# A change to a kernel

A Trainium2 kernel in raw Bass. Each change is traced through the code before it is run; then its result is given, and at the end why.

## The inputs

From the reference program:

~~~python
kernel_name = 'mk_seq_postln_d4_jaxref_r8_ce08e7'
~~~

The reference program's inputs, by name, type and shape:

~~~text
L0_attn_x: float32 [4, 1024, 128]
L0_attn_W_in: float32 [128, 128]
L0_attn_W_router: float32 [4, 128]
L0_attn_W_kv: float32 [256, 128]
L0_attn_W_beta: float32 [128, 128]
L0_attn_b_beta: float32 [4, 32]
L0_attn_W_q: float32 [32, 128]
L0_attn_W_out: float32 [128, 32]
L0_ffn_cn_w1: float32 [128, 128]
L0_ffn_cn_b1: float32 [128]
L0_ffn_cn_w2: float32 [128, 64]
L0_ffn_cn_b2: float32 [64]
L0_ffn_cn_w3: float32 [64, 32]
L0_ffn_cn_b3: float32 [32]
L0_ffn_cn_w4: float32 [32, 1]
L0_ffn_cn_b4: float32 [1]
L0_ffn_gc_w1: float32 [128, 64]
L0_ffn_gc_b1: float32 [64]
L0_ffn_gc_w2: float32 [64, 32]
L0_ffn_gc_b2: float32 [32]
L0_ffn_gc_w3: float32 [32, 1]
L0_ffn_gc_b3: float32 [1]
L0_ffn_adaptive_range: float32 [1]
L1_attn_pre_norm_w: float32 [128]
L1_attn_conv_w: float32 [128, 1, 4]
L1_attn_conv_b: float32 [128]
L1_attn_w_a: float32 [128, 128]
L1_attn_w_i: float32 [128, 128]
L1_attn_w_v: float32 [128, 128]
L1_attn_out_proj_w: float32 [128, 128]
L1_attn_decay_bias: float32 [128]
L1_attn_ffn_norm_w: float32 [128]
L1_attn_w_gate_up: float32 [1024, 128]
L1_attn_w_down: float32 [128, 512]
L1_ffn_weights: float32 [128, 128]
L1_ffn_scale: float32 [128]
L1_ffn_bias: float32 [128]
L2_attn_W_in: float32 [128, 136]
L2_attn_b_in: float32 [136]
L2_attn_W_g: float32 [136, 8]
L2_attn_b_g: float32 [8]
L2_attn_W_out: float32 [136, 128]
L2_attn_b_out: float32 [128]
L2_ffn_w_gate: float32 [352, 128]
L2_ffn_w_up: float32 [352, 128]
L2_ffn_w_down: float32 [128, 352]
L3_attn_ln1_w: float32 [2, 128]
L3_attn_ln2_w: float32 [2, 128]
L3_attn_x_maa: float32 [2, 128]
L3_attn_w_maa: float32 [2, 128]
L3_attn_k_maa: float32 [2, 128]
L3_attn_v_maa: float32 [2, 128]
L3_attn_r_maa: float32 [2, 128]
L3_attn_g_maa: float32 [2, 128]
L3_attn_tm_w1: float32 [2, 128, 160]
L3_attn_tm_w2: float32 [2, 5, 32, 128]
L3_attn_td_w1: float32 [2, 128, 64]
L3_attn_td_w2: float32 [2, 64, 128]
L3_attn_time_decay: float32 [2, 2, 64]
L3_attn_time_first: float32 [2, 2, 64]
L3_attn_Wr: float32 [2, 128, 128]
L3_attn_Wk: float32 [2, 128, 128]
L3_attn_Wv: float32 [2, 128, 128]
L3_attn_Wo: float32 [2, 128, 128]
L3_attn_Wg: float32 [2, 128, 128]
L3_attn_gn_w: float32 [2, 128]
L3_attn_gn_b: float32 [2, 128]
L3_attn_ck_maa: float32 [2, 128]
L3_attn_cr_maa: float32 [2, 128]
L3_attn_cWk: float32 [2, 128, 384]
L3_attn_cWv: float32 [2, 384, 128]
L3_attn_cWr: float32 [2, 128, 128]
L3_attn_ln_out_w: float32 [128]
L3_ffn_Wqkv: float32 [6, 128, 3072]
L3_ffn_q_scale: float32 [6, 64]
L3_ffn_k_scale: float32 [6, 64]
L3_ffn_Wo: float32 [6, 1024, 128]
L3_ffn_ln_g: float32 [6, 128]
L3_ffn_ln_b: float32 [6, 128]
L3_ffn_W1: float32 [6, 128, 682]
L3_ffn_b1: float32 [6, 682]
L3_ffn_W2: float32 [6, 341, 128]
L3_ffn_b2: float32 [6, 128]
~~~

## The kernel

This version passes the check below. Parts that the changes do not touch are left out, as marked.

~~~python
from contextlib import ExitStack
import numpy as np
import concourse.bass as bass
import concourse.mybir as mybir
F32 = mybir.dt.float32
U32 = mybir.dt.uint32
ALU = mybir.AluOpType
ACT = mybir.ActivationFunctionType
AX = mybir.AxisListType.X
P = 128
BATCH, SEQ = 4, 1024
TOK = BATCH * SEQ
TILE = 512
TILES = TOK // TILE
# ... lines 15 to 18 left out
        self.at = {}
# ... lines 20 to 22 left out
class Engine:
# ... lines 24 to 32 left out
    def name_last(self, *label):
        key = (self.layer, *label)
        assert key not in self.found.at, key
        self.found.at[key] = (self.layer, self.name, tuple(self.loops), self.n)
    def did(self, label=None):
        self.n += 1
        if label is not None:
            self.name_last(*(label if isinstance(label, tuple) else (label,)))
        return self.sems[self.layer, self.name], 1
    def loaded(self, label=None):
        self.n += 15
        return self.did(label)[0], 16
    def last(self):
        return self._value(self.layer, self.name, tuple(self.loops), self.n, 0, None)
    def after(self, *label, back=0, of=None, layer=None):
        key = (layer or self.layer, *label)
        if self.known is None:
            return self.sems[layer or self.layer, self.name], 1
        return self._value(*self.known.at[key], back, of)
    def _value(self, layer, name, loops, n, back, of):
# ... lines 53 to 60 left out
        for loop in loops:
            per, turns = self.known.per[layer, name, loop]
# ... lines 63 to 67 left out
    def turns(self, loop, count, also=()):
        return _Turns(self, loop, count, also)
    def everything(self, layer):
        if self.known is None:
# ... lines 72 to 78 left out
        at = self.fori.__enter__()
# ... lines 80 to 87 left out
            e.n = base + per * self.count
            del e.loops[self.loop]
def tok(t):
    return slice(t * TILE, (t + 1) * TILE)
# ... lines 92 to 103 stand in the diff
QBLK, HID = 16, 352
LAYERS = ["cells", "coupling", "recurrence", "binary", "scan", "fp4", "rwkv", "entry", "local", "exit"]
def constants():
    c = {}
    i = np.arange(P)
    c["ident"] = np.eye(P)
    c["mean"] = np.full((P, P), 1.0 / P)
    c["block32"] = (i[:, None] // 32 == i[None] // 32) * 1.0
    c["negblock32"] = -c["block32"]
# ... lines 113 to 129 left out
    at, n = {}, 0
    for name, a in parts.items():
        at[name] = (n, a.shape[1], a.shape[0])
# ... lines 133 to 144 left out
def layouts(i):
# ... lines 146 to 170 left out
    w["binary"] = {"w": i["L1_ffn_weights"].T, "scale": col(i["L1_ffn_scale"]), "bias": col(i["L1_ffn_bias"])}
# ... lines 172 to 178 left out
class Ring:
# ... lines 180 to 182 left out
    def restart(self, phase="", per_turn=None):
        self.phase, self.per_turn, self.filled, self.drained = phase, per_turn, 0, 0
class Core:
    def __init__(self, nc, ctx, ins, out, places, known, found, layers):
        self.nc, self.ins, self.out, self.layers = nc, ins, out, layers
        self.sems = {(a, e): ctx.enter_context(nc.semaphore(f"{a}_{e}_done"))
                     for a in ["setup", *LAYERS] for e in ("tensor", "scalar", "vector", "pool", "sync")}
        self.sems.update({(a, e): ctx.enter_context(nc.semaphore(f"{a}_{e}_landed"))
                          for a in ("entry", "local", "exit") for e in STREAMS})
        self.sems["setup", "sync_steps"] = ctx.enter_context(nc.semaphore("sync_steps"))
# ... lines 193 to 199 stand in the diff
        self.w_at = {k: at for k, (at, _) in places.items()}
        self.dram = ins
        self.wbuf = [sb("weights_even", [P, max(self.wsize[k] for k in LAYERS[0:7:2])]),
                     sb("weights_odd", [P, max(self.wsize[k] for k in [*LAYERS[1:7:2], "ffn"])])]
        self.small = sb("small", [P, 2048])
        self.small2 = sb("small2", [P, 512])
        self.half = ctx.enter_context(nc.sbuf_tensor("constants_bf16", [P, P + 2 * 4 * 64], mybir.dt.bfloat16))
        self.heads = sb("heads", [P, 160])
        ps = ctx.enter_context(nc.psum_tensor("banks", [P, BANKS, TILE], F32))
        self.bank = [ps[:, n, :] for n in range(BANKS)]
        self.to_act = Ring("to_act", self.bank[0:4])
        self.to_dve = Ring("to_dve", self.bank[4:8])
        self.work = Work(self.bank[0:3])
    def c(self, name):
        at, n, rows = self.const_at[name]
        return self.const[0:rows, at:at + n]
    def w(self, layer, name, a=0, n=None):
        at, m, rows = self.w_at[layer][name]
        buf = self.wbuf[LAYERS.index(layer) % 2]
        return buf[0:rows, at + a:at + (m if n is None else a + n)]
    def fill(self, e, ring, implied=False):
        k, n = ring.filled, len(ring.banks)
        ring.filled += 1
# ... lines 223 to 235 left out
    def product(self, e, ring, pairs, rows=P, cols=TILE, implied=False):
        bank, label = self.fill(e, ring, implied)
        for n, (w, x) in enumerate(pairs):
            mm = self.nc.tensor.matmul(bank[0:rows, 0:cols], w, x, start=n == 0, stop=n == len(pairs) - 1)
        mm.then_inc(*e.did(label))
    def norm_pe(self, e, tag, src, sq, ready, centre=True, mean="mean"):
# ... lines 242 to 248 left out
    def norm_act(self, e, tag, src, sq, ready, eps, centre=True):
# ... lines 250 to 264 left out
    def norm_dve(self, e, tag, src, sq, dst, ready, scale=None, centre=True):
# ... lines 266 to 272 left out
        for t in range(TILES):
            e.eng.wait_ge(*e.after(tag, "rstd", t))
            if scale is None:
                self.nc.vector.tensor_tensor(dst[:, tok(t)], src[:, tok(t)], sq[:, tok(t)], ALU.mult).then_inc(
                    *e.did((tag, "x", t)))
            else:
                self.nc.vector.scalar_tensor_tensor(dst[:, tok(t)], src[:, tok(t)], scale, sq[:, tok(t)],
# ... lines 280 to 282 left out
    def begin(self, e, layer, bias=0):
        before = "setup" if layer == self.layers[0] else self.layers[self.layers.index(layer) - 1]
        for sem, n in e.everything(before):
# ... lines 286 to 289 left out
            e.eng.wait_ge(*e.after("weights"))
def add_product(core, e, t, dst, x):
    bank, label = core.drain(e, core.to_dve)
    core.nc.vector.tensor_tensor(dst[:, tok(t)], x[:, tok(t)], bank, ALU.add).then_inc(*e.did(label))
# ... lines 294 to 311 stand in the diff
def seqtile(t):
    return t // 2, slice((t % 2) * TILE, (t % 2 + 1) * TILE)
def cells_tensor(core, e):
# ... lines 315 to 319 left out
    for t in range(TILES):
        pe.wait_ge(*e.after("xp", t))
    def per_sequence(weight):
        for h in range(2):
            bank, label = core.fill(e, core.to_dve)
            for b in range(BATCH):
                mm = nc.tensor.matmul(bank[32 * b:32 * b + 32, :], weight,
                                      u["xp"][:, b * SEQ + h * TILE:b * SEQ + (h + 1) * TILE],
                                      start=True, stop=True)
            mm.then_inc(*e.did(label))
    for n in range(BLK):
        per_sequence(w("wk", 32 * n, 32))
    for n in range(BLK):
        per_sequence(w("router32", 32 * n, 32))
    per_sequence(w("wq"))
# ... lines 335 to 411 stand in the diff
        core.product(e, core.to_dve, [(w("router32"), u["xp"][:, tok(t)])])
    for t in range(TILES):
        pe.wait_ge(*e.after("oexp", t))
        core.product(e, core.to_dve, [(core.c("sumn"), u["ex"][:, tok(t)])])
    for t in range(TILES):
        pe.wait_ge(*e.after("gated", t))
        core.product(e, core.to_dve, [(w("wout"), u["sq"][:, tok(t)])])
    core.norm_pe(e, "ln", core.b[1], core.b[2], ("y",))
    e.leave()
def cells_scalar(core, e):
    nc, act, u = core.nc, e.eng, cells_buffers(core)
    G = STEPS // 4
    core.begin(e, "cells", bias=256)
    for t in range(TILES):
        bank, label = core.drain(e, core.to_act)
        nc.scalar.activation(u["xp"][:, tok(t)], bank, ACT.Silu).then_inc(*e.did(label))
        core.found.at[("cells", "xp", t)] = core.found.at[("cells", *label)]
    for t in range(TILES):
        b, time = t // 2, t
        act.wait_ge(*e.after("k", t))
        nc.scalar.activation(u["tmp"][:, tok(t)], u["kn"][:, tok(t)], ACT.Square).then_inc(*e.did(("ksq", t)))
    for t in range(TILES):
# ... lines 434 to 472 stand in the diff
        act.wait_ge(*e.after("oshift", t))
        nc.scalar.activation(u["ex"][:, tok(t)], u["ex"][:, tok(t)], ACT.Exp).then_inc(*e.did(("oexp", t)))
    core.norm_act(e, "ln", core.b[1], core.b[2], ("y",), "eps5")
# ... lines 476 to 482 stand in the diff
    dve.wait_ge(*e.last())
    nc.vector.tensor_tensor(rest, bias, core.half[:, 0:TILE], ALU.subtract).then_inc(*e.did())
    dve.wait_ge(*e.last())
    nc.vector.tensor_copy(core.half[32:64, 0:TILE], rest[32:64]).then_inc(*e.did())
    nc.vector.tensor_copy(core.half[64:P, 0:TILE], rest[64:P]).then_inc(*e.did())
    dve.wait_ge(*e.last())
    nc.vector.tensor_tensor(rest[64:P], rest[64:P], core.half[64:P, 0:TILE], ALU.subtract).then_inc(*e.did())
    dve.wait_ge(*e.last())
    nc.vector.tensor_copy(core.half[64:P, 0:TILE], rest[64:P]).then_inc(*e.did())
    nc.vector.memset(core.half[:, TILE:TILE + P], 0.0).then_inc(*e.did())
# ... lines 493 to 499 stand in the diff
        core.found.at[("cells", "k", t)] = core.found.at[("cells", *label)]
    for t in range(TILES):
        bank, label = core.drain(e, core.to_dve)
        nc.vector.tensor_copy(u["lg"][:, tok(t)], bank).then_inc(*e.did(label))
    for h in range(2):
        bank, label = core.drain(e, core.to_dve)
        qd = u["qd"][:, 0:TOK].rearrange("p (t b) -> p t b", b=BATCH)[:, h * TILE:(h + 1) * TILE, :]
        tt(qd, bank.unsqueeze(2).broadcast_to([P, TILE, BATCH]),
           core.c("own_seq").unsqueeze(1).broadcast_to([P, TILE, BATCH]), ALU.mult).then_inc(*e.did(label))
    chain = lambda: dve.wait_ge(*e.last())
    lg = u["lg"][:, 0:TOK].rearrange("p (n t) -> p n t", n=BLK)
    ex = u["ex"][:, 0:TOK].rearrange("p (n t) -> p n t", n=BLK)
    wt = u["wt"][:, 0:TOK].rearrange("p (n t) -> p n t", n=BLK)
    row = [u["sq"][:, n * SEQ:(n + 1) * SEQ] for n in range(BLK)]
    chain()
    for n in range(BLK):
        first = True
        for m in [m for m in range(BLK) if m != n]:
            op = ALU.is_ge if m < n else ALU.is_gt
            tt(row[0] if first else row[1], lg[:, m, :], lg[:, n, :], op).then_inc(*e.did())
            chain()
            if not first:
                tt(row[0], row[0], row[1], ALU.add).then_inc(*e.did())
                chain()
            first = False
# ... lines 525 to 532 left out
    for t in range(TILES):
        dve.wait_ge(*e.after("knorm", t))
        nc.vector.tensor_scalar(u["tmp"][:, tok(t)], u["tmp"][:, tok(t)], 1e-6, None, ALU.add).then_inc(*e.did())
# ... lines 536 to 538 left out
        tt(u["kn"][:, tok(t)], u["kn"][:, tok(t)], u["tmp"][:, tok(t)], ALU.mult).then_inc(*e.did())
    dve.wait_ge(*e.after("lexp"))
    for a, b_, c_ in ((0, ex[:, 0, :], ex[:, 1, :]), (1, ex[:, 2, :], ex[:, 3, :])):
# ... lines 542 to 546 left out
    tt(wt, wt, ex, ALU.mult).then_inc(*e.did())
    chain()
    tt(wt, wt, row[0].unsqueeze(1).broadcast_to([P, BLK, SEQ]), ALU.mult).then_inc(*e.did())
    chain()
    tt(row[1], wt[:, 0, :], wt[:, 1, :], ALU.add).then_inc(*e.did())
    tt(row[2], wt[:, 2, :], wt[:, 3, :], ALU.add).then_inc(*e.did())
# ... lines 553 to 556 left out
    chain()
    tt(wt, wt, row[1].unsqueeze(1).broadcast_to([P, BLK, SEQ]), ALU.mult).then_inc(*e.did())
    chain()
# ... lines 560 to 668 stand in the diff
        for n in range(1, BLK):
            bank, label = core.drain(e, core.to_dve)
            chain()
            tt(u["lg"][:, tok(t)], u["lg"][:, tok(t)], bank, ALU.max).then_inc(*e.did(label))
        bank, label = core.drain(e, core.to_dve)
        chain()
        tt(u["ex"][:, tok(t)], bank, u["lg"][:, tok(t)], ALU.subtract).then_inc(*e.did(label))
        core.found.at[("cells", "oshift", t)] = core.found.at[("cells", *label)]
    for t in range(TILES):
        bank, label = core.drain(e, core.to_dve)
        nc.vector.reciprocal(u["lg"][:, tok(t)], bank).then_inc(*e.did(label))
    for t in range(TILES):
        sq = u["sq"][:, tok(t)]
        dve.wait_ge(*e.after("osig", t))
        tt(u["tmp"][:, tok(t)], u["tmp"][:, tok(t)], sq, ALU.mult).then_inc(*e.did())
        tt(u["lg"][:, tok(t)], u["lg"][:, tok(t)], sq, ALU.mult).then_inc(*e.did())
        chain()
        tt(u["tmp"][:, tok(t)], u["tmp"][:, tok(t)], u["lg"][:, tok(t)], ALU.mult).then_inc(*e.did())
        chain()
        tt(sq, u["tmp"][:, tok(t)], u["ex"][:, tok(t)], ALU.mult).then_inc(*e.did(("gated", t)))
# ... lines 689 to 692 left out
def cells_pool(core, e):
    nc, pool, u = core.nc, e.eng, cells_buffers(core)
    core.begin(e, "cells", bias=256)
    full = lambda a: a.rearrange("p (n i) -> p n i", n=BLK)
# ... lines 697 to 710 stand in the diff
            if s == HALF_STEPS:
# ... lines 712 to 725 stand in the diff
    pe, b, sm = e.eng, core.b, core.small
    w = lambda *a: core.w("coupling", *a)
    core.begin(e, "coupling")
# ... lines 729 to 756 left out
        bank, label = core.drain(e, core.to_act)
# ... lines 758 to 772 left out
def coupling_vector(core, e):
    nc, dve, b, sm = core.nc, e.eng, core.b, core.small
    w = lambda *a: core.w("coupling", *a)
    chain = lambda: dve.wait_ge(*e.last())
# ... lines 777 to 787 left out
    for c in range(CYCLES):
        src = b[5] if c else core.x
# ... lines 790 to 843 left out
        bank, label = core.drain(e, core.to_act)
# ... lines 845 to 849 left out
        bank, label = core.drain(e, core.to_act)
# ... lines 851 to 868 left out
    tt, ts, stt = nc.vector.tensor_tensor, nc.vector.tensor_scalar, nc.vector.scalar_tensor_tensor
    w = lambda *a: core.w("recurrence", *a)
    chain = lambda: dve.wait_ge(*e.last())
# ... lines 872 to 876 left out
        at = s * SEQ
# ... lines 878 to 897 left out
        bank, label = core.drain(e, core.to_dve)
# ... lines 899 to 942 left out
        bank, label = core.drain(e, core.to_dve)
# ... lines 944 to 947 left out
        bank, label = core.drain(e, core.to_dve)
# ... lines 949 to 979 left out
    chain = lambda: dve.wait_ge(*e.last())
# ... lines 981 to 985 left out
        bank, label = core.drain(e, core.to_dve)
# ... lines 987 to 1017 left out
        bank, label = core.drain(e, core.to_act)
        nc.scalar.activation(b[0][:, tok(t)], bank, ACT.Identity, bias=w("bin_e")).then_inc(*e.did(label))
        bank, label = core.drain(e, core.to_act)
# ... lines 1021 to 1023 left out
        bank, label = core.drain(e, core.to_act)
# ... lines 1025 to 1031 left out
    chain = lambda: dve.wait_ge(*e.last())
# ... lines 1033 to 1043 left out
        bank, label = core.drain(e, core.to_dve)
# ... lines 1045 to 1050 left out
SLOT = 2048
def round_fp4(core, e, tag, mag, sign, out, other, n, weights_of_sign=True):
    nc, sm = core.nc, core.small
    tt, ts, stt = nc.vector.tensor_tensor, nc.vector.tensor_scalar, nc.vector.scalar_tensor_tensor
    chain = lambda: e.eng.wait_ge(*e.last())
# ... lines 1056 to 1058 left out
    spread = lambda a: a.unsqueeze(2).broadcast_to([P, k, QBLK])
# ... lines 1060 to 1086 left out
def fp4_buffers(core):
    b = core.b
    half = lambda a, g: a[:, g % 2 * SLOT:g % 2 * SLOT + SLOT]
# ... lines 1090 to 1095 left out
WCOLS = [("gate", 0), ("up", 3 * P), ("down", 6 * P)]
WTOT = 6 * P + HID
def fp4_tensor(core, e):
    nc, pe, u = core.nc, e.eng, fp4_buffers(core)
    ident = core.c("ident")
    core.begin(e, "fp4")
    for t in range(TILES):
        bank, label = core.fill(e, core.to_act)
        for j in range(4):
            a = t * TILE + j * P
            mm = nc.tensor.transpose(bank[:, j * P:(j + 1) * P], core.x[:, a:a + P], ident)
        mm.then_inc(*e.did(label))
    pe.wait_ge(*e.after("wq"))
    for n in range(2):
        bank, label = core.fill(e, core.to_dve)
        for k, (a, m) in enumerate(KC):
            mm = nc.tensor.transpose(bank[:, a:a + m], u["wq"][0:m, WCOLS[n][1] + k * P:WCOLS[n][1] + (k + 1) * P],
                                     ident[0:m, 0:m])
        mm.then_inc(*e.did(label))
    bank, label = core.fill(e, core.to_dve)
    for k, (a, m) in enumerate(KC):
        mm = nc.tensor.transpose(bank[0:m, k * P:(k + 1) * P], u["wq"][:, 6 * P + a:6 * P + a + m], ident)
    mm.then_inc(*e.did(label))
    for g in range(4):
        pe.wait_ge(*e.after("xq", g))
        for t in (2 * g, 2 * g + 1):
            bank, label = core.fill(e, core.to_dve)
            for j in range(4):
                mm = nc.tensor.transpose(bank[:, j * P:(j + 1) * P],
# ... lines 1125 to 1133 left out
    for g in range(TILES):
# ... lines 1135 to 1137 left out
        for k, (a, m) in enumerate(KC):
            bank, label = core.fill(e, core.to_act)
            for j in range(4):
                mm = nc.tensor.transpose(bank[0:m, j * P:(j + 1) * P], u["q"](g)[:, j * HID + a:j * HID + a + m], ident)
# ... lines 1142 to 1150 left out
    for w, at, n in [("gate", 0, 3 * P), ("up", 3 * P, 3 * P), ("down", 6 * P, HID)]:
# ... lines 1152 to 1155 left out
        bank, label = core.drain(e, core.to_act)
# ... lines 1157 to 1188 left out
def fp4_vector(core, e):
# ... lines 1190 to 1193 left out
    for g in range(4):
        cut = slice(g * SEQ, (g + 1) * SEQ)
# ... lines 1196 to 1198 left out
        bank, label = core.drain(e, core.to_dve)
# ... lines 1200 to 1207 left out
        bank, label = core.drain(e, core.to_dve)
# ... lines 1209 to 1218 left out
        bank, label = core.drain(e, core.to_dve)
# ... lines 1220 to 1232 left out
RL, HS, WC = 2, 64, 16
# ... lines 1234 to 1252 left out
def rwkv_tensor(core, e):
    nc, pe, b, sm = core.nc, e.eng, core.b, core.small
    w = lambda r, name, *a: core.w("rwkv", f"{r}{name}", *a)
    ident = core.c("ident")
    core.begin(e, "rwkv")
    for r in range(RL):
# ... lines 1259 to 1275 left out
        for d in range(WC):
            for t in range(TILES):
                pe.wait_ge(*e.after(f"{r}pair", d, t))
                n = (TILE // WC) * (WC - d)
                src = b[7][:, tok(t)] if d == 0 else b[7][:, tok(t)].rearrange("p (c s) -> p c s", s=WC)[:, :, d:WC]
                core.product(e, core.to_dve, [(core.c("block64"), src)], cols=n)
        for s in range(BATCH):
# ... lines 1283 to 1293 left out
            S = b[6 + s % 2]
            for half in range(2):
                bank, label = core.fill(e, core.to_dve)
                for c in range(32 * half, 32 * half + 32):
# ... lines 1298 to 1301 left out
                    for h in range(2):
                        rows = slice(64 * h, 64 * h + 64)
                        mm = nc.tensor.matmul(bank[rows, (c % 32) * WC:(c % 32 + 1) * WC],
# ... lines 1305 to 1323 left out
def rwkv_scalar(core, e):
# ... lines 1325 to 1329 left out
    for r in range(RL):
# ... lines 1331 to 1368 left out
        for s in range(BATCH):
            for j in range(8):
# ... lines 1371 to 1379 left out
                for half in range(2):
                    bank, label = core.drain(e, core.to_act)
                    src = bank.rearrange("p (c v) -> p c v", v=P)
                    dst = b[6 + s % 2][:, (j * 8 + half * 4) * HS:(j * 8 + half * 4 + 4) * HS].rearrange(
# ... lines 1384 to 1400 left out
def rwkv_vector(core, e):
    nc, dve, b, sm = core.nc, e.eng, core.b, core.small
    tt, ts, stt = nc.vector.tensor_tensor, nc.vector.tensor_scalar, nc.vector.scalar_tensor_tensor
    w = lambda r, name, *a: core.w("rwkv", f"{r}{name}", *a)
    alias = lambda new, label: e.found.at.__setitem__(("rwkv", *new), e.found.at[("rwkv", *label)])
    chain = lambda: dve.wait_ge(*e.last())
# ... lines 1407 to 1418 left out
    for r in range(RL):
# ... lines 1420 to 1439 left out
        C, X, R, K, V, OUT, T = b[0], b[6], b[2], b[3], b[4], b[1], b[7]
# ... lines 1441 to 1578 left out
DEPTH, HEADS, HEAD, WIN = 6, 16, 64, 32
GROUPS = HEADS // 4
SUBS = TILE // P
HALVES = SEQ // TILE
QUARTERS, QTOK = 4, SEQ // 4
# ... lines 1584 to 1586 left out
MASKED = -1e25
# ... lines 1588 to 1592 left out
    half = np.arange(0, HEAD, 2, dtype=f)
# ... lines 1594 to 1604 left out
    first = np.where(seen & (k >= WIN), 0, MASKED)
    spread = (np.arange(P)[:, None] // 32 == np.arange(32)[None] // 8) * 1.0
# ... lines 1607 to 1619 left out
        for side, at in (("a", 0), ("gate", INNER)):
            w["b1" + side] = rows_of(col(g("b1")[at:at + INNER]))
        out["ffn"].append(w)
        half = lambda k, u: np.tile(col(g(k)[32 * u:32 * u + 32]), (4, 1))
# ... lines 1624 to 1631 left out
        self.banks, self.filled = banks, 0
# ... lines 1633 to 1647 left out
def local_buffers(core):
    b = core.b
    cut = lambda a, at, n: a[:, at:at + n]
    units = lambda a, n: a.rearrange("p (g u t) -> p g u t", u=2, t=n)
    even = core.wbuf[0]
    return dict(
        Z=b[8], Q=[units(cut(b[1], n * 2048, 2048), QTOK) for n in range(2)],
        K=[units(cut(a, 0, 2304), WIN + QTOK) for a in (b[2], b[0])],
# ... lines 1656 to 1663 left out
        sq=[cut(a, 3328, TILE) for a in (b[2], b[0])] + [cut(even, 3584 + n * TILE, TILE) for n in range(2)],
# ... lines 1665 to 1677 left out
def ffn_w(core, name, a=0, n=None):
    at, m, rows = core.w_at["ffn"][name]
# ... lines 1680 to 1690 left out
    st = core.streams(e)
# ... lines 1692 to 1738 left out
        src = scratch.rearrange("(g r) t -> r g t", r=4)[r].unsqueeze(0).broadcast_to([32, GROUPS, QTOK])
# ... lines 1740 to 1747 left out
    st = core.streams(e)
# ... lines 1749 to 1790 left out
    st = core.streams(e)
# ... lines 1792 to 1803 left out
class LocalTensor:
    def __init__(self, core, e):
        self.core, self.e, self.nc, self.pe, self.u = core, e, core.nc, e.eng, local_buffers(core)
        core.work.filled = 0
# ... lines 1808 to 1819 left out
        bank = self.core.work.fill(e, f, name, g)
# ... lines 1821 to 1826 left out
        bank = self.core.work.fill(e, f, name, "sums")
# ... lines 1828 to 1830 left out
                mm = self.nc.tensor.matmul(bank[32 * g:32 * g + 32, 0:QTOK], self.core.c("spread"),
                                           u["sq"][g][:, n * QTOK:(n + 1) * QTOK], start=n == 0, stop=n == 1,
                                           skip_group_check=True)
        mm.then_inc(*e.did(("filled", f, name, "sums")))
    def score_masks(self, f, jj):
        e, pe, u, nc, core = self.e, self.pe, self.u, self.nc, self.core
# ... lines 1837 to 1842 left out
        for bank in u["score_banks"]:
# ... lines 1844 to 1846 left out
    def score(self, f, jj, win):
        e, u = self.e, self.u
        place = [bank.rearrange("p (g w k) -> p g w k", g=2, k=2 * WIN) for bank in u["score_banks"]]
        Q, K = u["Q"][f % 2], u["K"][f % 2]
        at = jj * P + win * WIN
# ... lines 1852 to 1867 left out
        at = (2 * f + jj) * P + win * WIN
# ... lines 1869 to 1875 left out
        bank = u["value_banks"][win % 2]
# ... lines 1877 to 1893 left out
                    mm = self.nc.tensor.matmul(u["out_bank"][32 * win:32 * win + 32, jj * P:(jj + 1) * P],
                                               u["probT"][jj][:, 4 * g + win, n, :],
                                               u["slots"][(k + n - 1) % SLOTS][:, g * P:(g + 1) * P],
                                               start=(n, g) == (0 if k else 1, 0), stop=(n, g) == terms[-1],
                                               skip_group_check=True)
# ... lines 1899 to 1903 left out
            mm = self.nc.tensor.transpose(u["out_bank"][:, (2 + n) * P:(3 + n) * P], u["attention"][:, n * P:(n + 1) * P],
                                          self.core.c("ident"))
# ... lines 1906 to 1908 left out
        bank = self.core.work.fill(e, "mean", h)
# ... lines 1910 to 1917 left out
        bank = self.core.work.fill(e, "variance", h)
# ... lines 1919 to 1926 left out
        for side, at in (("gate", INNER + a), ("a", a)):
# ... lines 1928 to 1932 left out
        bank = self.core.work.fill(e, "down", h)
# ... lines 1934 to 1979 left out
    for name, at, m in (("ident", 0, P), ("mask", P, n), ("mask_first", P + n, n)):
# ... lines 1981 to 2067 left out
        self.core, self.e, self.nc, self.act, self.u = core, e, core.nc, e.eng, local_buffers(core)
# ... lines 2069 to 2173 left out
        self.core, self.e, self.nc, self.dve, self.u = core, e, core.nc, e.eng, local_buffers(core)
    def chain(self):
        self.dve.wait_ge(*self.e.last())
    def rope(self, f, name, g):
        e, dve, u, n = self.e, self.dve, self.u, NAMES.index(name)
        p, a, bank = 4 * n + g, (f + 1) % QUARTERS, self.core.work.place(e, f, name, g)
# ... lines 2180 to 2186 left out
        at = slice(a * QTOK, (a + 1) * QTOK)
# ... lines 2188 to 2209 left out
        for b, bank in enumerate(banks):
            self.nc.vector.tensor_reduce(top[:, 8 * b:8 * b + 8], bank, AX, ALU.max).then_inc(*e.did())
        self.chain()
        for b, bank in enumerate(banks):
# ... lines 2214 to 2511 left out
~~~

## The check

Each version is built for the chip and then run in the instruction-level simulator with its race detector on. The run must end, and the outputs must be finite and agree with the reference within bounds. A version can fail by a data race, a semaphore race, a deadlock, NaN or inf, wrong values, a read of memory that it has not written, or a refusal by the build. The simulator fills memory that was never written with NaN and refuses most reads of bytes that still belong to an earlier tile.

## Change 1, to the kernel above

~~~diff
--- before.py
+++ after.py
@@ -92,12 +92,9 @@
 def seq(b):
     return slice(b * SEQ, (b + 1) * SEQ)
 BLK, NST = 4, 32
-STEPS = 32
-PARTS = 1
+STEPS = 64
 HALF_STEPS = STEPS // 2
 CELL_TURNS = SEQ // STEPS
-NB = BLK // PARTS
-HALF = NB * NST
 FFN = 512
 CHUNK = 64
 SD = 8
@@ -193,7 +190,7 @@
         self.known, self.found = known, found
         sb = lambda name, shape: ctx.enter_context(nc.sbuf_tensor(name, shape, F32))
         self.x = sb("hidden", [P, TOK])
-        self.b = [sb(f"big{n}", [P, TOK + (BATCH * STEPS if n == 0 else 0)]) for n in range(9)]
+        self.b = [sb(f"big{n}", [P, TOK + int(n == 1)]) for n in range(9)]
         self.const_at, n = columns(constants())
         self.const = sb("constants_on_chip", [P, n])
         self.wsize = {k: n for k, (_, n) in places.items()}
@@ -294,18 +291,17 @@
     e.found.at[(e.layer, "y", t)] = e.found.at[(e.layer, *label)]
 def cells_buffers(core):
     b = core.b
-    st = core.b[7]
-    cut = lambda a, n: st[:, a:a + n]
+    cut = lambda a, n: b[7][:, a:a + n]
+    by_step = lambda a: cut(a, BLK * STEPS).rearrange("p (n s) -> p n s", n=BLK)
     return dict(
-        xp=b[0], kn=b[1], wt=b[2], knext=b[3], qd=b[4], lg=b[5], ex=b[6], tmp=b[7], sq=b[8],
-        xrep=b[5].rearrange("p (s c) -> p s c", c=P), beta=b[6].rearrange("p (s c) -> p s c", c=P),
-        kn_c=cut(0, 128).rearrange("p (n s) -> p n s", n=4), w_c=cut(128, 128).rearrange("p (n s) -> p n s", n=4),
-        om_c=cut(256, 128).rearrange("p (n s) -> p n s", n=4), qd_c=cut(384, 128),
-        S=[cut(512, 128), cut(640, 128)], aS=cut(768, 128), bS=cut(896, 128), kT=cut(1024, 128),
-        kS=[cut(1664, 128), cut(1792, 128)],
-        **{k: cut(at, 128).rearrange("p (n s) -> p n s", n=4) for k, at in (("kw_c", 1920), ("ko_c", 2048), ("knext_c", 2176))},
-        outer=cut(1152, 128), arg=cut(1280, 128), T=cut(1408, 128), wT=cut(1536, 128),
-        out_bank=[core.bank[4], core.bank[7]],
+        xp=b[0], kn=b[1], wt=b[2], v=b[3], qd=b[4], lg=b[5], ex=b[6], tmp=b[7], sq=b[8], beta=b[5],
+        own=b[6].rearrange("p (s c) -> p s c", c=P),
+        S=[cut(0, 128), cut(128, 128)], aS=cut(256, 128), bS=cut(384, 128), kT=cut(512, 128),
+        kS=[cut(640, 128), cut(768, 128)], qd_c=cut(896, BATCH * STEPS), vb=[cut(1152, 256), cut(1408, 256)],
+        kn_c=by_step(2048), w_c=by_step(2304), om_c=by_step(2560), knext_c=by_step(2816), kw_c=by_step(3072),
+        ko_c=by_step(3328),
+        step_bank=core.bank[0:2], outer=core.bank[2][:, 0:128], wT=core.bank[2][:, 128:256],
+        arg=core.bank[3][:, 0:128], T=core.bank[3][:, 128:256], out_bank=[core.bank[4], core.bank[7]],
     )
 def half_steps(h):
     return slice(h * HALF_STEPS, (h + 1) * HALF_STEPS)
@@ -335,77 +331,64 @@
     for t in range(TILES):
         pe.wait_ge(*e.after("ksq", t))
         core.product(e, core.to_act, [(core.c("block32"), u["tmp"][:, tok(t)])])
-    G = STEPS // 4
-    logit_bank = [core.bank[5], core.bank[6]]
-    def values(s, label):
-        for h in range(PARTS):
-            mm = nc.tensor.matmul(core.bank[s % 2 * 2 + h][:, 0:HALF], u["xrep"][:, s, :], w("wv", h * HALF, HALF),
-                                  start=True, stop=False, skip_group_check=True)
-        mm.then_inc(*e.did(label))
-    def logits(g, m):
-        bank = logit_bank[g % 2]
-        if m == 0:
-            nc.tensor.matmul(bank, core.half[:, TILE:TILE + P], core.half[:, 0:TILE], start=True, stop=False,
-                             skip_group_check=True)
-        return nc.tensor.matmul(bank[:, m * P:(m + 1) * P], u["xrep"][:, 4 * g + m, :], w("wbeta"),
-                                start=False, stop=m == 3, skip_group_check=True)
-    pe.wait_ge(*e.after("staged"))
-    pe.wait_ge(*e.after("lexp"))
-    for g in range(G):
-        pe.wait_ge(*e.after("xrep0", g))
+    for k in range(core.to_act.filled - 4, core.to_act.filled):
+        pe.wait_ge(*e.after("drained", "to_act", core.to_act.phase, k))
+    def all_tokens(bank, weight, g, start):
+        for m in range(4):
+            for b in range(BATCH):
+                at = b * SEQ + (4 * g + m) * HALF_STEPS
+                mm = nc.tensor.matmul(bank[32 * b:32 * b + 32, m * P:(m + 1) * P], u["xp"][:, at:at + HALF_STEPS], weight,
+                                      start=start, stop=True, skip_group_check=True)
+        return mm
+    for g in range(TILES):
         if g >= 2:
-            pe.wait_ge(*e.after("beta0", g - 2))
-        for m in range(4):
-            mm = logits(g, m)
-        mm.then_inc(*e.did(("logits0", g)))
-    pe.wait_ge(*e.after("beta0", G - 1))
-    pe.wait_ge(*e.after("coefficients"))
-    values(0, ("v0",))
+            pe.wait_ge(*e.after("v_kept", g - 2))
+        all_tokens(core.bank[g % 2], w("wv"), g, True).then_inc(*e.did(("v_all", g)))
+    for g in range(TILES):
+        if g >= 2:
+            pe.wait_ge(*e.after("beta_kept", g - 2))
+        bank = core.bank[2 + g % 2]
+        nc.tensor.matmul(bank, core.half[:, TILE:TILE + P], core.half[:, 0:TILE], start=True, stop=False,
+                         skip_group_check=True)
+        all_tokens(bank, w("wbeta"), g, False).then_inc(*e.did(("beta_all", g)))
+    def value_and_beta(s, label):
+        nc.tensor.matmul(u["step_bank"][s % 2][:, 0:2 * P], u["own"][:, s % HALF_STEPS, :], u["vb"][s // HALF_STEPS], start=True, stop=False, skip_group_check=True).then_inc(*e.did(label))
     def read_out(s, label):
         bank, c = u["out_bank"][s // HALF_STEPS], s % HALF_STEPS * BATCH
         nc.tensor.matmul(bank[:, c:c + BATCH], u["S"][(s + 1) % 2], u["qd_c"][:, s * BATCH:(s + 1) * BATCH],
                          start=True, stop=True, skip_group_check=True).then_inc(*e.did(label))
-    with e.turns("time", SEQ // STEPS):
+    pe.wait_ge(*e.after("vb_first"))
+    pe.wait_ge(*e.after("own"))
+    pe.wait_ge(*e.after("coefficients"))
+    value_and_beta(0, "v_first")
+    with e.turns("time", CELL_TURNS):
         for s in range(STEPS):
-            at = lambda x, h: x[:, h * HALF:(h + 1) * HALF]
-            pe.wait_ge(*(e.after("kS", s - 1) if s else e.after("kS", STEPS - 1, back=1)))
-            for h in range(PARTS):
-                nc.tensor.matmul(core.bank[s % 2 * 2 + h][:, 0:HALF], core.c("negblock32"),
-                                 at(u["kS"][(s - 1) % 2], h), start=False, stop=False, skip_group_check=True)
-            for h in range(PARTS):
-                pe.wait_ge(*(e.after("kT", s - 1, h) if s else e.after("kT", STEPS - 1, h, back=1)))
-                nc.tensor.matmul(core.bank[s % 2 * 2 + h][:, 0:HALF], core.c("negblock32"),
-                                 at(u["kT"], h), start=False, stop=True,
-                                 skip_group_check=True).then_inc(*e.did(("delta", s, h)))
-            if s > 0:
-                pe.wait_ge(*e.after("S", s - 1, PARTS - 1))
-            else:
-                pe.wait_ge(*e.after("S", STEPS - 1, PARTS - 1, back=1))
+            before, back = (s - 1) % STEPS, {} if s else {"back": 1}
+            bank = u["step_bank"][s % 2][:, 0:P]
+            pe.wait_ge(*e.after("kS", before, **back))
+            pe.wait_ge(*e.after("bS", s, **back))
+            nc.tensor.matmul(bank, core.c("negblock32"), u["kS"][before % 2], start=False, stop=False, skip_group_check=True)
+            pe.wait_ge(*e.after("kT", before, **back))
+            nc.tensor.matmul(bank, core.c("negblock32"), u["kT"], start=False, stop=True,
+                             skip_group_check=True).then_inc(*e.did(("delta", s)))
+            pe.wait_ge(*e.after("S", before, **back))
             if s == 1:
                 pe.wait_ge(*e.after("qd_c", 0, back=1))
                 pe.wait_ge(*e.after("out", 0, back=1))
             if s == HALF_STEPS + 1:
                 pe.wait_ge(*e.after("qd_c", 1))
                 pe.wait_ge(*e.after("out", 1))
-            read_out((s - 1) % STEPS, ("Sq", (s - 1) % STEPS))
-            if s >= 1:
-                pe.wait_ge(*e.after("outer", s - 1, PARTS - 1))
-            else:
-                pe.wait_ge(*e.after("outer", STEPS - 1, PARTS - 1, back=1))
-            if (s + 1) % 4 == 0:
-                pe.wait_ge(*(e.after("xrep", (s + 1) // 4, back=1) if s + 1 < STEPS else e.after("xrep", 0)))
-            values((s + 1) % STEPS, ("v", (s + 1) % STEPS))
-            g, m = (s // 4 - 1) % G, s % 4
-            if m == 0:
-                pe.wait_ge(*e.after("xrep", g, back=int(s < 4)))
-                pe.wait_ge(*e.after("beta", (g - 2) % G, back=int(s < 8)))
-            mm = logits(g, m)
-            if m == 3:
-                mm.then_inc(*e.did(("logits", g)))
-    pe.wait_ge(*e.after("S", STEPS - 1, PARTS - 1))
+            read_out(before, ("Sq", before))
+            pe.wait_ge(*e.after("outer", before, **back))
+            if s + 1 == HALF_STEPS:
+                pe.wait_ge(*e.after("vb", 1))
+            if s + 1 == STEPS:
+                pe.wait_ge(*e.after("vb", 0))
+            value_and_beta((s + 1) % STEPS, ("v", (s + 1) % STEPS))
+    pe.wait_ge(*e.after("S", STEPS - 1))
     read_out(STEPS - 1, "Sq_last")
-    for label in [("beta", G - 1), ("out_last",)]:
-        pe.wait_ge(*e.after(*label))
+    pe.wait_ge(*e.after("bS", 0))
+    pe.wait_ge(*e.after("out_last"))
     for t in range(TILES):
         for n in range(BLK):
             core.product(e, core.to_dve, [(w("router128", P * n, P), u["xp"][:, tok(t)])])
@@ -434,39 +417,65 @@
         bank, label = core.drain(e, core.to_act)
         nc.scalar.activation(u["tmp"][:, tok(t)], bank, ACT.Sqrt).then_inc(*e.did(label))
         core.found.at[("cells", "knorm", t)] = core.found.at[("cells", *label)]
+    for g in range(TILES):
+        act.wait_ge(*e.after("v_all", g))
+        nc.scalar.activation(u["v"][:, tok(g)], core.bank[g % 2], ACT.Copy).then_inc(*e.did(("v_kept", g)))
     act.wait_ge(*e.after("lmax"))
     nc.scalar.activation(u["ex"][:, 0:TOK], u["lg"][:, 0:TOK], ACT.Exp).then_inc(*e.did("lexp"))
+    for g in range(TILES):
+        act.wait_ge(*e.after("beta_all", g))
+        if g == 0:
+            act.wait_ge(*e.after("lexp"))
+        nc.scalar.activation(u["beta"][:, tok(g)], core.bank[2 + g % 2], ACT.Sigmoid).then_inc(*e.did(("beta_kept", g)))
     act.wait_ge(*e.after("staged"))
-    def repeat_x(g, start, label, turn=None):
-        src = u["xp"][:, start:start + TOK].rearrange("p (b t) -> p t b", b=BATCH)
-        src = src[:, 0:4, :] if turn is None else src[:, bass.ds(turn * STEPS, 4), :]
-        nc.scalar.activation(u["xrep"][:, 4 * g:4 * g + 4, :].rearrange("p s (b j) -> p s b j", b=BATCH),
-                             src.unsqueeze(3).broadcast_to([P, 4, BATCH, 32]), ACT.Copy).then_inc(*e.did(label))
-    for g in range(G):
-        repeat_x(g, 4 * g, ("xrep0", g))
-    for g in range(G):
-        act.wait_ge(*e.after("logits0", g))
-        nc.scalar.activation(u["beta"][:, 4 * g:4 * g + 4, :].rearrange("p s c -> p (s c)"),
-                             core.bank[5 + g % 2], ACT.Sigmoid).then_inc(*e.did(("beta0", g)))
+    def copy(dst, src, label=None):
+        nc.scalar.activation(dst, src, ACT.Copy).then_inc(*e.did(label))
+    def copy_steps(dst, name, h, start, label):
+        last = {"knext_c": 1}.get(dst, 0)
+        src = u[name][:, last:TOK + last].rearrange("p (n t) -> p n t", n=BLK)
+        copy(u[dst][:, :, half_steps(h)], src[:, :, bass.ds(start, HALF_STEPS)], label)
+    def copy_tile(name, h, start, label):
+        at = {"v": 0, "beta": P}[name]
+        copy(u["vb"][h][:, at:at + P], u[name][:, bass.ds(start, P)], label)
+    def keep_out(h, at, label):
+        out = u["sq"][:, 0:TOK].rearrange("p (b t) -> p b t", b=BATCH)[:, :, at]
+        copy(out, u["out_bank"][h][:, 0:HALF_STEPS * BATCH].rearrange("p (t b) -> p b t", b=BATCH), label)
+    ident = core.c("ident").rearrange("p (b s) -> p s b", b=BATCH).unsqueeze(3).broadcast_to([P, HALF_STEPS, BATCH, 32])
+    copy(u["own"].rearrange("p s (b j) -> p s b j", b=BATCH), ident, "own")
+    act.wait_ge(*e.after("beta_kept", TILES - 1))
+    copy(u["vb"][0][:, 0:P], u["v"][:, 0:P])
+    copy(u["vb"][0][:, P:2 * P], u["beta"][:, 0:P], "vb_first")
+    act.wait_ge(*e.after("coefficients"))
     nc.scalar.preload_act_table(ACT.Sigmoid)
-    with e.turns("time", SEQ // STEPS) as turn:
+    with e.turns("time", CELL_TURNS) as turn:
+        after, earlier_turn = ((turn + 1) % CELL_TURNS) * STEPS, ((turn + CELL_TURNS - 1) % CELL_TURNS) * STEPS
         for s in range(STEPS):
-            for h in range(PARTS):
-                act.wait_ge(*e.after("arg", s, h))
-                if s % 4 == 3 and h == PARTS - 1:
-                    act.wait_ge(*(e.after("v", s)))
-                nc.scalar.activation(u["T"][:, h * HALF:(h + 1) * HALF], u["arg"][:, h * HALF:(h + 1) * HALF],
-                                     ACT.Tanh).then_inc(*e.did(("T", s, h)))
-            if s % 4 == 3:
-                g = s // 4
-                repeat_x(g, STEPS + 4 * g, ("xrep", g), turn)
-            if s % 4 == 0:
-                g = (s // 4 - 2) % G
-                act.wait_ge(*e.after("bS", 4 * g + 3, back=int(s < 8)))
-                act.wait_ge(*e.after("logits", g, back=int(s < 4)))
-                nc.scalar.activation(u["beta"][:, 4 * g:4 * g + 4, :].rearrange("p s c -> p (s c)"),
-                                     core.bank[5 + g % 2], ACT.Sigmoid).then_inc(*e.did(("beta", g)))
+            act.wait_ge(*e.after("arg", s))
+            nc.scalar.activation(u["T"], u["arg"], ACT.Tanh).then_inc(*e.did(("T", s)))
+            h = 0 if s >= HALF_STEPS else 1
+            start = after if h == 0 else turn * STEPS + HALF_STEPS
+            chore = s % HALF_STEPS
+            if chore == 2:
+                copy_steps("w_c", "wt", h, start, ("w_c", h))
+            if chore == 3:
+                copy_steps("knext_c", "kn", h, start, ("knext_c", h))
+            if chore == 4:
+                copy_steps("kn_c", "kn", h, start, ("kn_c", h))
+            if chore == 5:
+                act.wait_ge(*e.after("Sq", HALF_STEPS - 1 if h == 0 else STEPS - 1))
+                copy(u["qd_c"][:, h * P:(h + 1) * P], u["qd"][:, bass.ds(start * BATCH, P)], ("qd_c", h))
+            if chore == 6:
+                done = turn * STEPS if h == 0 else earlier_turn + HALF_STEPS
+                keep_out(h, bass.ds(done, HALF_STEPS), ("out", h))
+            if chore == 7:
+                act.wait_ge(*e.after("v", HALF_STEPS - 1 if h == 0 else STEPS - 1, **({"back": 1} if h else {})))
+                copy_tile("v", h, start * BATCH, None)
+            if chore == 8:
+                copy_tile("beta", h, start * BATCH, ("vb", h))
+    act.wait_ge(*e.after("Sq_last"))
+    keep_out(1, slice(SEQ - HALF_STEPS, SEQ), "out_last")
     act.wait_ge(*e.after("out_last"))
+    act.wait_ge(*e.after("bS", 0))
     for t in range(TILES):
         nc.scalar.activation(u["tmp"][:, tok(t)], u["sq"][:, tok(t)], ACT.Sigmoid).then_inc(*e.did(("osig", t)))
     for t in range(TILES):
@@ -476,7 +485,7 @@
     e.leave()
 def cells_vector(core, e):
     nc, dve, u = core.nc, e.eng, cells_buffers(core)
-    tt, G = nc.vector.tensor_tensor, STEPS // 4
+    tt = nc.vector.tensor_tensor
     core.begin(e, "cells", bias=512)
     bias, rest = core.w("cells", "bbeta"), core.small[:, 0:TILE]
     nc.vector.tensor_copy(core.half[:, 0:TILE], bias).then_inc(*e.did())
@@ -493,7 +502,6 @@
     dve.wait_ge(*e.last())
     for row in (0, 32, 64):
         nc.vector.memset(core.half[row:row + 1, TILE:TILE + P], 1.0).then_inc(*e.did())
-    nc.vector.memset(u["xp"][:, TOK:], 0.0).then_inc(*e.did("xp_pad"))
     for t in range(TILES):
         bank, label = core.drain(e, core.to_dve)
         nc.vector.tensor_copy(u["kn"][:, tok(t)], bank).then_inc(*e.did(label))
@@ -560,109 +568,60 @@
     nc.vector.memset(u["tmp"][:, 0:2048], 0.0).then_inc(*e.did("staged"))
     chain()
     kn = u["kn"][:, 0:TOK].rearrange("p (n t) -> p n t", n=BLK)
-    knext = u["knext"].rearrange("p (n t) -> p n t", n=BLK)
-    nc.vector.tensor_copy(knext[:, :, 0:SEQ - 1], kn[:, :, 1:SEQ]).then_inc(*e.did())
-    nc.vector.memset(knext[:, :, SEQ - 1:SEQ], 0.0).then_inc(*e.did("knext"))
+    nc.vector.memset(u["kn"][:, TOK:], 0.0).then_inc(*e.did())
     for bank in u["out_bank"]:
         nc.vector.memset(bank[:, 0:HALF_STEPS * BATCH], 0.0).then_inc(*e.did())
     chain()
-    def copy_key(h, at):
-        nc.vector.tensor_copy(u["kn_c"][:, :, half_steps(h)], kn[:, :, at]).then_inc(*e.did())
-    def copy_weight(h, at):
-        nc.vector.tensor_copy(u["w_c"][:, :, half_steps(h)], wt[:, :, at]).then_inc(*e.did())
     def rest_of_weight(h, label):
-        chain()
         nc.vector.tensor_scalar(u["om_c"][:, :, half_steps(h)], u["w_c"][:, :, half_steps(h)], -1.0, 1.0, ALU.mult,
                                 ALU.add).then_inc(*e.did(label))
-    def copy_next_key(h, at, label):
-        nc.vector.tensor_copy(u["knext_c"][:, :, half_steps(h)], knext[:, :, at]).then_inc(*e.did(label))
     def weigh_next_key(h):
-        chain()
         tt(u["kw_c"][:, :, half_steps(h)], u["knext_c"][:, :, half_steps(h)], u["w_c"][:, :, half_steps(h)],
            ALU.mult).then_inc(*e.did())
-    def copy_query(h, start, label):
-        n = HALF_STEPS * BATCH
-        nc.vector.tensor_scalar(u["qd_c"][:, h * n:(h + 1) * n], u["qd"][:, bass.ds(start, n)], 1.0, None,
-                                ALU.mult).then_inc(*e.did(label))
-    def keep_out(h, at, label):
-        out = u["sq"][:, 0:TOK].rearrange("p (b t) -> p b t", b=BATCH)[:, :, at]
-        bank = u["out_bank"][h][:, 0:HALF_STEPS * BATCH]
-        nc.vector.tensor_scalar(out, bank.rearrange("p (t b) -> p b t", b=BATCH), 1.0, None, ALU.mult).then_inc(
-            *e.did(label))
-    copy_key(0, half_steps(0))
-    copy_weight(0, half_steps(0))
+    nc.vector.tensor_copy(u["kn_c"][:, :, half_steps(0)], kn[:, :, half_steps(0)]).then_inc(*e.did())
+    nc.vector.tensor_copy(u["w_c"][:, :, half_steps(0)], wt[:, :, half_steps(0)]).then_inc(*e.did())
+    nc.vector.tensor_copy(u["knext_c"][:, :, half_steps(0)], kn[:, :, 1:HALF_STEPS + 1]).then_inc(*e.did())
+    nc.vector.tensor_copy(u["qd_c"][:, 0:P], u["qd"][:, 0:P]).then_inc(*e.did())
+    chain()
     rest_of_weight(0, None)
-    copy_next_key(0, half_steps(0), "keys_first")
     weigh_next_key(0)
-    copy_query(0, 0, "coefficients")
-    dve.wait_ge(*e.after("beta0", G - 1))
-    chain()
-    def spread(v, s, h):
-        return v[:, NB * h:NB * h + NB, s].unsqueeze(2).broadcast_to([P, NB, NST])
-    cut = lambda a, h: a[:, h * HALF:(h + 1) * HALF].rearrange("p (n i) -> p n i", n=NB)
-    with e.turns("time", CELL_TURNS) as turn:
-        after, back_one = ((turn + 1) % CELL_TURNS) * STEPS, ((turn + CELL_TURNS - 1) % CELL_TURNS) * STEPS
-        first, second = bass.ds(after, HALF_STEPS), bass.ds(turn * STEPS + HALF_STEPS, HALF_STEPS)
+    e.name_last("coefficients")
+    chain()
+    def spread(v, s):
+        return v[:, :, s].unsqueeze(2).broadcast_to([P, BLK, NST])
+    cut = lambda a: a.rearrange("p (n i) -> p n i", n=BLK)
+    with e.turns("time", CELL_TURNS):
         for s in range(STEPS):
-            S, new = u["S"][s % 2], u["S"][(s + 1) % 2]
-            for h in range(PARTS):
-                dve.wait_ge(*e.after("delta", s, h))
-                bank = core.bank[s % 2 * 2 + h][:, 0:HALF].rearrange("p (n i) -> p n i", n=NB)
-                tt(cut(u["outer"], h), bank, spread(u["kn_c"], s, h), ALU.mult).then_inc(*e.did(("outer", s, h)))
-            for h in range(PARTS):
-                dve.wait_ge(*e.after("outer", s, h))
-                tt(cut(u["arg"], h), cut(u["outer"], h), cut(u["bS"], h), ALU.add).then_inc(*e.did(("arg", s, h)))
-            if s == 1:
-                copy_key(1, second)
-            if s == 2:
-                copy_weight(1, second)
-            if s == 3:
-                rest_of_weight(1, ("om_c", 1))
-            if s == 4:
-                copy_next_key(1, second, ("knext_c", 1))
-            if s == 5:
-                weigh_next_key(1)
-            if s == 6:
-                dve.wait_ge(*e.after("Sq", STEPS - 1))
-                copy_query(1, turn * (STEPS * BATCH) + HALF_STEPS * BATCH, ("qd_c", 1))
-            if s == 7:
-                keep_out(1, bass.ds(back_one + HALF_STEPS, HALF_STEPS), ("out", 1))
-            if s == HALF_STEPS + 1:
-                copy_key(0, first)
-            if s == HALF_STEPS + 2:
-                copy_weight(0, first)
-            if s == HALF_STEPS + 3:
-                rest_of_weight(0, ("om_c", 0))
-            if s == HALF_STEPS + 4:
-                copy_next_key(0, first, ("knext_c", 0))
-            if s == HALF_STEPS + 5:
-                weigh_next_key(0)
-            if s == HALF_STEPS + 6:
-                dve.wait_ge(*e.after("Sq", HALF_STEPS - 1))
-                copy_query(0, after * BATCH, ("qd_c", 0))
-            if s == HALF_STEPS + 7:
-                keep_out(0, bass.ds(turn * STEPS, HALF_STEPS), ("out", 0))
-            for h in range(PARTS):
-                dve.wait_ge(*e.after("T", s, h))
-                tt(cut(u["kT"], h), cut(u["T"], h), spread(u["kw_c"], s, h), ALU.mult).then_inc(*e.did(("kT", s, h)))
-                tt(cut(u["wT"], h), cut(u["T"], h), spread(u["w_c"], s, h), ALU.mult).then_inc(*e.did(("wT", s, h)))
-            for h in range(PARTS):
-                dve.wait_ge(*e.after("aS", s))
-                if s > 1:
-                    dve.wait_ge(*e.after("Sq", s - 2))
-                else:
-                    dve.wait_ge(*e.after("Sq", STEPS - 2 + s, back=1 - s))
-                dve.wait_ge(*e.after("wT", s, h))
-                tt(cut(new, h), cut(u["wT"], h), cut(u["aS"], h), ALU.add).then_inc(*e.did(("S", s, h)))
-            ahead = (s + 1) % STEPS
-            if ahead % 4 == 0:
-                dve.wait_ge(*e.after("beta", ahead // 4, back=int(0 < ahead // 4 < G - 2)))
-            dve.wait_ge(*e.after("S", s, PARTS - 1))
-            tt(u["bS"], new, u["beta"][:, ahead, :], ALU.mult).then_inc(*e.did(("bS", ahead)))
-    dve.wait_ge(*e.after("Sq_last"))
-    keep_out(1, slice(SEQ - HALF_STEPS, SEQ), "out_last")
-    chain()
-    dve.wait_ge(*e.after("xrep", STEPS // 4 - 1))
+            new, ahead = u["S"][(s + 1) % 2], (s + 1) % STEPS
+            if s == 0:
+                dve.wait_ge(*e.after("kn_c", 0, back=1))
+            if s == HALF_STEPS:
+                dve.wait_ge(*e.after("kn_c", 1))
+            dve.wait_ge(*e.after("delta", s))
+            tt(cut(u["outer"]), cut(u["step_bank"][s % 2][:, 0:P]), spread(u["kn_c"], s), ALU.mult).then_inc(
+                *e.did(("outer", s)))
+            dve.wait_ge(*e.after("outer", s))
+            tt(u["arg"], u["outer"], u["bS"], ALU.add).then_inc(*e.did(("arg", s)))
+            half, chore = 0 if s >= HALF_STEPS else 1, s % HALF_STEPS
+            if chore == 4:
+                dve.wait_ge(*e.after("w_c", half))
+                rest_of_weight(half, ("om_c", half))
+            if chore == 5:
+                dve.wait_ge(*e.after("knext_c", half))
+                weigh_next_key(half)
+            dve.wait_ge(*e.after("T", s))
+            tt(cut(u["kT"]), cut(u["T"]), spread(u["kw_c"], s), ALU.mult).then_inc(*e.did(("kT", s)))
+            tt(cut(u["wT"]), cut(u["T"]), spread(u["w_c"], s), ALU.mult).then_inc(*e.did(("wT", s)))
+            dve.wait_ge(*e.after("aS", s))
+            if s > 1:
+                dve.wait_ge(*e.after("Sq", s - 2))
+            else:
+                dve.wait_ge(*e.after("Sq", STEPS - 2 + s, back=1 - s))
+            dve.wait_ge(*e.after("wT", s))
+            tt(new, u["wT"], u["aS"], ALU.add).then_inc(*e.did(("S", s)))
+            dve.wait_ge(*e.after("v", ahead))
+            dve.wait_ge(*e.after("S", s))
+            tt(u["bS"], new, u["step_bank"][ahead % 2][:, P:2 * P], ALU.mult).then_inc(*e.did(("bS", ahead)))
     for t in range(TILES):
         bank, label = core.drain(e, core.to_dve)
         nc.vector.tensor_copy(u["lg"][:, tok(t)], bank).then_inc(*e.did(label))
@@ -697,14 +656,13 @@
     def rest_of_next_key(h, label):
         nc.gpsimd.tensor_tensor(u["ko_c"][:, :, half_steps(h)], u["knext_c"][:, :, half_steps(h)],
                                 u["om_c"][:, :, half_steps(h)], ALU.mult).then_inc(*e.did(label))
-    pool.wait_ge(*e.after("keys_first"))
+    pool.wait_ge(*e.after("coefficients"))
     rest_of_next_key(0, "ko_first")
     pool.wait_ge(*e.last())
     with e.turns("time", CELL_TURNS):
         for s in range(STEPS):
             S = u["S"][s % 2]
-            for h in range(PARTS):
-                pool.wait_ge(*(e.after("S", s - 1, h) if s else e.after("S", STEPS - 1, h, back=1)))
+            pool.wait_ge(*(e.after("S", s - 1) if s else e.after("S", STEPS - 1, back=1)))
             by = lambda v: v[:, :, s].unsqueeze(2).broadcast_to([P, BLK, NST])
             if s == 0:
                 pool.wait_ge(*e.after("ko_c", 0, back=1))
@@ -712,14 +670,11 @@
                 pool.wait_ge(*e.after("ko_c", 1))
             nc.gpsimd.tensor_tensor(full(u["kS"][s % 2]), full(S), by(u["ko_c"]), ALU.mult).then_inc(*e.did(("kS", s)))
             nc.gpsimd.tensor_tensor(full(u["aS"]), full(S), by(u["om_c"]), ALU.mult).then_inc(*e.did(("aS", s)))
-            if s == 6:
-                pool.wait_ge(*e.after("om_c", 1))
-                pool.wait_ge(*e.after("knext_c", 1))
-                rest_of_next_key(1, ("ko_c", 1))
-            if s == HALF_STEPS + 6:
-                pool.wait_ge(*e.after("om_c", 0))
-                pool.wait_ge(*e.after("knext_c", 0))
-                rest_of_next_key(0, ("ko_c", 0))
+            half, chore = 0 if s >= HALF_STEPS else 1, s % HALF_STEPS
+            if chore == 6:
+                pool.wait_ge(*e.after("om_c", half))
+                pool.wait_ge(*e.after("knext_c", half))
+                rest_of_next_key(half, ("ko_c", half))
     e.leave()
 CYCLES, BASE = 3, 0.1
 def coupling_tensor(core, e):
~~~

### Trace

1. Hunks in order.
- Constants: `STEPS` 32→64, so `HALF_STEPS`=32 and `CELL_TURNS`=16; `PARTS`, `NB`, `HALF` removed.
- `self.b`: big0 loses 128 columns, big1 gains one (4097).
- `cells_buffers`: adds `v`=b[3], `beta`=b[5], `own`=b[6], `vb`; `outer`/`wT` move to PSUM bank 2, `arg`/`T` to bank 3; `step_bank` is banks 0-1.
- Tensor: `v_all`, `beta_all` before the loop; one `value_and_beta` per step.
- Scalar: keeps v and beta, builds `own`, takes the copy chores and `keep_out`.
- Vector: chores shrink; `knext` and `xp_pad` go; `bS` reads PSUM.
- Pool: follows the new labels.

2. Space and layout. big0 drops 128 floats per partition and big1 gains one, so the total shrinks. In b[7]: S 0-255, aS 256, bS 384, kT 512, kS 640-895, `qd_c` 896-1151, `vb` 1152-1663, coefficients 2048-3583 in 256s (4×64). Nothing overlaps. `own` needs 32×128=4096, the width of b[6]. Whether a left-out layer rearranges the whole of b[1] cannot be seen.

3. Are the v tiles laid out as `own` selects them? `at = b * SEQ + (4 * g + m) * HALF_STEPS` puts sequence b, time 32c+s in partition 32b+s, columns 128c. `copy_tile` starts at `start * BATCH`; time 32 gives column 128, chunk 1. `own[p,s,(b,j)]` is `ident[p, 32b+s]`, so output partition 32b+j receives row 32b+s. That is the value for sequence b at step s, so the selection is right.

4. Bias under `beta_all`. The bias matmul has `start=True` over 128 partitions × 512 columns, then sixteen `start=False` writes of 32×128 add. The Trainium skill on PSUM says bits are set per quadrant and column, so all of them accumulate. `v_all` uses start=True on each piece and accumulates nothing. The removed `staged` wait had covered `core.half`; PE already waited `ksq`, which scalar issues after `k`, which vector counts after its writes to `half` on one counter. Ordered.

5. Does `beta_kept` overwrite `lg` (b[5]) too early? The old `xrep` waited `staged`; now the write follows `lexp`. The rank reads of `lg` precede the exp, and `act.wait_ge(*e.after("lmax"))` stands before `lexp`. Lines 525-532 are left out; the printed operations after `lexp` read ex, wt and rows. No printed line makes a conflict. `own` over ex comes after `staged`, which follows `tt(wt, wt, ex, ...)`.

6. Banks before the loop. PE waits the last four `to_act` drains before bank 0; `v_kept g-2` and `beta_kept g-2` guard reuse. `vb_first` follows every kept copy on scalar, so `value_and_beta(0)` and vector's first use of banks 2-3 (after `delta 0`) come later. The drain label's spelling is in left-out lines.

7. Initial values. The `staged` memset zeroes columns 0-2047: S, bS, kT, kS and both halves of `qd_c`. `read_out(63)` in turn 0 therefore multiplies zeros. `out_bank` columns 0-127 are memset. The first wraparound `keep_out` writes times 992-1023, which `out_last` rewrites.

8. Step bank in the loop. Step 0: PE waits kS 63 and bS 0 with back=1, writes bank 0 columns 0-127, then `value_and_beta(1)` into bank 1 after outer 63 of the turn before. Vector at the end of step 0 waits `v 1` and reads bank 1 columns 128-255. Could PE's delta 1 collide there? `pe.wait_ge(*e.after("bS", s, **back))` precedes it. Step 31: `value_and_beta(32)` waits `vb 1`. Step 63: v 0 waits `vb 0`, and bS 0 waits v 0 of the same turn. Bank reuse at s+1 needs outer(s-1) finished, and bS(s-1) came earlier on vector. Held.

9. Beta columns are read with no stop=True of their own. The old logits had `stop=m == 3`, so columns m=0..2 had none either, but the read came after the group's final stop. The skill allows a synchronised read of a partial sum, and the matmuls carry `skip_group_check=True`. A small unknown remains in the simulator.

10. Banks 2 and 3. Bank 2 is vector's alone in the loop. In bank 3 scalar reads `arg(s)` and writes `T(s)` while vector, past arg(s), touches only SBUF until `after("T", s)`. Vector's next arg write follows that wait. Each tensor_tensor has exactly one PSUM input: outer with bS, T with kw_c, wT with aS, bank with S.

11. Chores, half 1. s=2: scalar rewrites `w_c`[32:64] after arg 2, hence after wT 63. s=3: `knext_c`; pool's earlier read is ordered through kS 2 → delta 3 → arg 3. s=4: `kn_c`; vector waits `kn_c 1` at s=32. s=4: vector waits `w_c` and writes om_c, whose pool reader aS 63 has been waited on. s=5: kw_c after `knext_c`. s=6: pool waits both. s=7-8: `vb[1]` after v 63 with back=1. Half 0 repeats at 34-40, `vb[0]` after v 31, which PE issues at step 30. No cycle: each chore waits on an earlier step.

12. `qd_c` and out. h=1, s=5 waits Sq 63, issued at step 0 of this turn; PE waits `qd_c 1` and `out 1` at s=33. h=0, s=37 waits Sq 31 (step 32); PE waits both with back=1 at s=1. Scalar reads bank 7 while PE writes bank 4, and the reverse.

13. Shifted keys. `kn[:, 1:TOK+1]` at t=1023 gives the next block's first key, where the old code had 0. Only kT/kS for step 1024 use it, and no delta follows. The last column is memset before `coefficients`, which scalar waits.

14. After the loop. `out_last` follows `Sq_last`; PE waits it and bS 0, then refills banks. Scalar's tmp writes wait bS 0, hence aS 63, and PE's vb reads precede Sq_last (matmuls complete in order). Vector rewrites b[5] and b[6] only after those products. Ordered.

15. No fault found. The riskiest new access is vector's read of beta columns in a bank PE shares, closed by the bS wait before delta. What remains is left-out users of b[1], label spelling and the open group. The forecast is a pass.

Verdict before the run: it passes the check (chance of passing: 77 in 100).

### Result

The version passed the check. It also gave the right result on a Trainium2 chip.

## Why change 1 passed

A near version failed with a data race:

~~~text
RaceCondition: Single-core race (core 0)
WRITE(big7) without proper synchronization with prior op READ(big7) which is DVE instruction #6309, but this WRITE is only synchronized with DVE instructions through #6308.
Prior Instruction I-16160 : DVE TensorTensor wait:S[cells_vector_done]>=R[DVE_tmp_16157] out=[dt.float32@big7_set+384:[[4096, 128], [1, 128]]] in=[dt.float32@big7_set:[[4096, 128], [1, 128]], dt.float32@banks_set+128:[[4096, 128], [1, 128]]] op=AluOpType.mult  update:S[cells_vector_done]++1
[cut]
~~~

From that version to this one:

~~~diff
--- before.py
+++ after.py
@@ -476,4 +476,5 @@
     keep_out(1, slice(SEQ - HALF_STEPS, SEQ), "out_last")
     act.wait_ge(*e.after("out_last"))
+    act.wait_ge(*e.after("bS", 0))
     for t in range(TILES):
         nc.scalar.activation(u["tmp"][:, tok(t)], u["sq"][:, tok(t)], ACT.Sigmoid).then_inc(*e.did(("osig", t)))
~~~

The likeliest place to break is the end of the time loop, where `tmp` (all of `b[7]`) becomes ordinary space again. The last vector operation of step 63 is `tt(u["bS"], new, u["step_bank"][ahead % 2][:, P:2 * P], ALU.mult)` with `ahead` 0. It reads S at columns 0-127 of big7 and writes bS at 384-511. The message's read has those operands: big7+0 and banks+128 in, big7+384 out.

Nothing else on scalar's path waits for it. PE waits `e.after("S", STEPS - 1)` before `Sq_last`, and scalar reaches `out_last` through `Sq_last`. That orders scalar after S 63 only, the vector instruction just before bS 0. This fits "only synchronized with DVE instructions through #6308" while the read is #6309. The message does not name the writer; it is likely the first `osig` Sigmoid, which writes columns 0-511 of `tmp`.

The added scalar wait, `act.wait_ge(*e.after("bS", 0))`, closes the gap. PE carries its own wait on bS 0, but nothing in the printed scalar code before the first `osig` inherits it.

The deciding rule, from the message: a write must be synchronised with the last operation that reads those bytes, not with the one before it. The passing run and the chip result agree with this.

The trace in hindsight. Step 14 decided it: "Scalar's tmp writes wait bS 0" is the line whose absence makes the near version fail. Step 15 instead ranked the shared step bank as the riskiest access, closed by the bS wait before delta; removing that one was not run.

No step that the verdict rests on is false. Step 10's "exactly one PSUM input" is too wide: `weigh_next_key` is a `tensor_tensor` with two SBUF inputs and none from PSUM, and the limit is at most one. The recounts hold: 992-1023 for the wraparound, sixteen 32×128 pieces, coefficients 2048-3583, chores at 2-8 and 34-40.

Steps 2, 5 and 6 rested partly on left-out lines (users of `b[1]`, lines 525-532, the drain label). The result settles these for this build, and step 9's open group as far as the simulator judges it; the chip run also gave the right result.

To carry over. When loop scratch is reused after a loop, find the last instruction of the final trip on each engine that touches it, here a product made for a next step that never comes, and check that the new writer waits for that instruction and not only for the result before it.
